# A change to a kernel

A Trainium2 kernel in raw Bass. Each change is traced through the code before it is run; then its result is given, and at the end why.

## The inputs

The reference program's inputs, by name, type and shape:

~~~text
x: float32 [3125, 128]
src: int32 [100000]
dst: int32 [100000]
L0_gnn_Wl0: float32 [128, 256]
L0_gnn_bl0: float32 [256]
L0_gnn_Wr0: float32 [128, 256]
L0_gnn_Wl1: float32 [256, 128]
L0_gnn_bl1: float32 [128]
L0_gnn_Wr1: float32 [256, 128]
L0_gnn_scale0: float32 []
L0_gnn_scale1: float32 []
L1_gnn_in_W: float32 [128, 128]
L1_gnn_in_b: float32 [128]
L1_gnn_dn_W: float32 [3, 128, 128]
L1_gnn_dn_b: float32 [3, 128]
L1_gnn_dn_g: float32 [3, 128]
L1_gnn_dn_beta: float32 [3, 128]
L1_gnn_pool_w: float32 [3, 128]
L1_gnn_bot_W: float32 [128, 128]
L1_gnn_bot_b: float32 [128]
L1_gnn_up_W: float32 [3, 256, 128]
L1_gnn_up_b: float32 [3, 128]
L1_gnn_up_g: float32 [3, 128]
L1_gnn_up_beta: float32 [3, 128]
L1_gnn_out_W: float32 [128, 128]
L1_gnn_out_b: float32 [128]
~~~

## The kernel

This version passes the check below. Parts that the changes do not touch are left out, as marked.

~~~python
from contextlib import ExitStack
import concourse.bass as bass
from concourse import mybir
ALU = mybir.AluOpType
ACT = mybir.ActivationFunctionType
AX = mybir.AxisListType
F32 = mybir.dt.float32
F16 = mybir.dt.float16
BF16 = mybir.dt.bfloat16
FP8 = mybir.dt.float8e4
I32 = mybir.dt.int32
U32 = mybir.dt.uint32
# ... lines 13 to 66 left out
PACKINGS = 2
LEVEL_TILES = tuple(-(-n // P) for n in LAYOUT_NODES)
# ... lines 69 to 127 left out
def gnn_kernel(nc, a, out):
    with ExitStack() as ctx:
# ... lines 130 to 295 left out
        psum = ctx.enter_context(nc.psum_tensor("psum", [P, 8, 512], F32))
# ... lines 297 to 397 left out
        act_turned = sem("act_turned")
# ... lines 399 to 406 left out
        skip_kept = sem("skip_kept")
        skip_hi = sem("skip_hi")
        skip_lo = sem("skip_lo")
        skip_summed = sem("skip_summed")
# ... lines 411 to 423 left out
        skip_out = gen_used = sem("skip_out_or_gen_used")
# ... lines 425 to 468 left out
        SKIP_OUT = (3, 4, 8, 11, 12)
        SKIP_GROUPS = [len((threes if lv == 0 else fours)(LEVEL_TILES[lv])) for lv in range(PACKINGS)]
# ... lines 471 to 772 left out
        def _(dve):
# ... lines 774 to 1381 left out
            def unet(add_x, scale_rows):
# ... lines 1383 to 1394 left out
                def turn(level):
                    for u in range(1, turns(level), 2):
                        e, k, bank, to, source = turn_unit(level, u)
                        if level == 1 and u in (len(half_units(1)), len(half_units(1)) + 1):
                            dve.wait_ge(skip_out, SKIP_OUT[2])
# ... lines 1400 to 1404 left out
                def pick(level):
# ... lines 1406 to 1424 left out
                    if level == 0:
# ... lines 1426 to 1429 left out
                        dve.wait_ge(score_ready, SKIP_GROUPS[0])
# ... lines 1431 to 1587 left out
                for i, (kind, level, slot, slots, norm) in enumerate(CONVS):
# ... lines 1589 to 1631 left out
                    if i == SKIP_CONV[1]:
                        dve.wait_ge(skip_out, SKIP_OUT[4])
# ... lines 1634 to 1695 left out
        def _(act):
# ... lines 1697 to 1834 left out
            with act.If(general < 1):
# ... lines 1836 to 1888 left out
                def keep_skip():
                    for g, (t0, n) in enumerate(fours(LEVEL_TILES[1])):
                        act.wait_ge(skip_turned, before(SKIP_GROUPS, 1) + g + 1)
                        copy(skip_raw[:, t0 * P:(t0 + n) * P], psum[:, 6 + g % 2, 0:n * P]).then_inc(skip_kept, 1)
                def skip_high(level):
                    for g, (t0, n) in enumerate(threes(LEVEL_TILES[level])):
                        act.wait_ge(*((score_ready, g + 1) if level == 0 else (skip_kept, SKIP_GROUPS[1])))
# ... lines 1896 to 1898 left out
                def take_skip(p):
# ... lines 1900 to 1902 left out
                    for b in range(b0, b1):
                        c0, width = SKIP_BLOCKS[level][b]
                        copy(to[:, c0:c0 + width], psum[:, bank + b - b0, 0:width], scale=unfit[:, SKIP_CONV[level]:SKIP_CONV[level] + 1]).then_inc(skip_out, 1)
                normed = 0
                for i, (kind, level, slot, slots, norm) in enumerate(CONVS):
                    n_tiles = LEVEL_TILES[level]
                    x, agg = level_x[level], level_agg[kind, level]
                    if i in POOLED:
# ... lines 1911 to 1922 left out
                        for u in range(0, turns(below) if below < PACKINGS else 0, 2):
                            e, k, bank, to, source = turn_unit(below, u)
                            if u in (len(half_units(below)), len(half_units(below)) + 1):
                                if below == 0:
                                    take_skip(1)
                                else:
                                    copy(skip_total[0][:, 0:4 * BLOCK], skip_stage).then_inc(skip_out, 1)
# ... lines 1930 to 2002 left out
        def input_bound(pe, i, bank, rows=None):
# ... lines 2004 to 2012 left out
        def _(pe):
# ... lines 2014 to 2359 left out
                                    last = pe.matmul(psum[:, g, (t - t0) * P:(t - t0 + 1) * P], nodes_t[:, t * P:(t + 1) * P],
                                                     weights[:, slot, :], start=True, stop=True)
                                last.then_inc(hw_ready, 1)
                        pe.wait_ge(tie_ready, level)
                        tied = pe.value_load(tie[0:1, 0:1], min_val=0, max_val=1)
                        with pe.If(tied > 0):
                            rounds = [n for _, steps in tie_keys(level - 1) for n in [FAN] * len(steps) + [2]]
                            for r, n in enumerate(rounds):
                                pe.wait_ge(tie_in[level - 1], r + 1)
                                pe.matmul(psum[:, 7, 0:n], ones[:], search[:, 16:16 + n], start=True, stop=True).then_inc(tie_out[level - 1], 1)
                        degree_sums(level)
                        turn_degrees(level)
                    if i in UNSCALED:
                        n = UNSCALED.index(i)
                        pe.wait_ge(abs_ready, 2 + n)
                        input_bound(pe, i, 7).then_inc(bound_ready, 1)
                        fit_row(pe, len(CONVS) - len(UNSCALED) + n)
                    pe.wait_ge(dkrows_ready, max(c[1] for c in CONVS[:i + 1]) + 1)
                    if kind == "up":
                        up += 1
                        pe.wait_ge(xs_in, DMA * up)
                    pe.wait_ge(weights_fit, len(CONVS) - len(UNSCALED) + sum(u <= i for u in UNSCALED))
                    inputs = [nodes_t, skip_t][:slots]
                    waited = [not rest]
                    def products(g):
                        t0, n = GROUPS4[g]
                        if g >= 4:
                            pe.wait_ge(lo_ready, TILES * i + 4 * (g - 3))
                        for t in range(t0, t0 + n):
                            if t * P == HALF and not waited[0]:
                                pe.wait_ge(xt_ready, i)
                                waited[0] = True
                            for k, x in enumerate(inputs):
                                last = pe.matmul(psum[:, 4 + g % 4, (t - t0) * P:(t - t0 + 1) * P], x[:, t * P:(t + 1) * P],
                                                 weights[:, slot + k, :], start=(k == 0), stop=(k == slots - 1))
                        last.then_inc(hw_ready, 1)
                    if i not in POOLED:
                        for g in range(3):
                            products(g)
                    aggregate(FIRST_UNIT + i, lambda t, k: parts0[:, t, k, :], lo_ready, TILES * i + 1,
                              None if i in POOLED else products)
                pe.wait_ge(xt_ready, len(CONVS))
                for g, (t0, n) in enumerate(GROUPS4):
                    for t in range(t0, t0 + n):
                        last = pe.transpose(psum[:, g, (t - t0) * P:(t - t0 + 1) * P], agg_t[:, t * P:(t + 1) * P], ident[:])
                    last.then_inc(final_turned, 1)
            def skip_rows():
                slot = CONVS[SKIP_CONV[1]][2] + 1
                for g, (t0, n) in enumerate(fours(LEVEL_TILES[1])):
                    if g >= 2:
                        pe.wait_ge(skip_kept, g - 1)
                    for t in range(t0, t0 + n):
                        last = pe.matmul(psum[:, 6 + g % 2, (t - t0) * P:(t - t0 + 1) * P], level_x[1][:, t * P:(t + 1) * P],
                                         weights[:, slot, :], start=True, stop=True)
                    last.then_inc(skip_turned, 1)
            def scored_rows(below, made_by):
                for g, (t0, n) in enumerate(threes(LEVEL_TILES[below])):
                    if g >= SCORE_RING and below == 0:
                        pe.wait_ge(skip_lo, 3 * (g - SCORE_RING + 1))
                    elif g >= RING and below > 0:
                        pe.wait_ge(node_rows_out, before(L_RAW, below) + g - RING + 1)
                    for t in range(t0, t0 + n):
                        pe.wait_ge(xt_ready, x_arrived(made_by, t))
                        last = pe.matmul(scored_group(below, g, n)[:, t - t0, :], level_x[below][:, t * P:(t + 1) * P], scored[:, below, :],
                                         start=True, stop=True)
                    last.then_inc(skip_turned if below == 0 else hw_kept, 1)
            def skip_sums(p, n0, n1):
                level, b0, b1, bank = SKIP_PASSES[p]
                blocks = b1 - b0
                for n in range(n0, n1):
                    t, rest = divmod(n, 2 * blocks)
                    k, b = divmod(rest, blocks)
                    if rest == 0:
                        pe.wait_ge(skip_lo, before(LEVEL_TILES, level) + t + 1)
                    c0, width = SKIP_BLOCKS[level][b0 + b]
                    rows = adj[:, t * PAD + c0:t * PAD + c0 + width] if level == 0 else packed_adj[1][:, t, c0:c0 + width]
                    last = pe.matmul(psum[:, bank + b, 0:width], skip_parts[level][:, t, k, :], rows,
                                     start=(t == 0 and k == 0), stop=(t == LEVEL_TILES[level] - 1 and k == 1))
                if n1 == skip_sizes(p):
                    last.then_inc(skip_summed, 1)
# ... lines 2440 to 2445 stand in the diff
                tied = pe.value_load(tie[0:1, 0:1], min_val=0, max_val=1)
                with pe.If(tied > 0):
                    ties = 0
                    for n in [2] + [n for _, steps in tie_keys(below) for n in [FAN] * len(steps) + [2]]:
                        ties += 1
                        pe.wait_ge(tie_in[below], ties)
                        pe.matmul(psum[:, 7, 0:n], ones[:], search[:, 16:16 + n], start=True, stop=True).then_inc(tie_out[below], 1)
                    for part in again:
                        ties += 1
                        pe.wait_ge(tie_in[below], ties)
                        part().then_inc(tie_out[below], 1)
            def pack(level, below, b_tiles, n_tiles, groups):
                skips = (0, 2)[below]
                def tile_sums():
                    return pe.matmul(psum[0:b_tiles, 6, 64:64 + P], kept16[:, 0:b_tiles], ones_h[:], start=True, stop=True)
                def ranks():
                    pe.matmul(psum[:, 6, 32:32 + b_tiles], lower_h[:], kept16[:, 0:b_tiles], start=True, stop=False)
                    return pe.matmul(psum[:, 6, 32:32 + b_tiles], tile_counts[0:b_tiles, :], lower_h[0:b_tiles, 0:b_tiles], start=False, stop=True)
                pe.wait_ge(node_rows_out, before(L_RAW, level))
                tile_sums().then_inc(tile_counted, 1)
                skip_sums(skips, SKIP_PICK[below][0], SKIP_PICK[below][1])
                pe.wait_ge(counts_out, level)
                ranks().then_inc(ranks_ready, 1)
                skip_sums(skips, SKIP_PICK[below][1], SKIP_PICK[below][2])
                settle(below, (tile_sums, ranks))
                skip_sums(skips, SKIP_PICK[below][2], SKIP_PICK[below][3])
                pe.wait_ge(node_rows_out, before(L_RAW, level))
                picks = r34(picks_at[below], -(-b_tiles // 2) * P).bitcast(F16).rearrange("p (t n i) -> p t n i", n=P, i=2)
                for k, (t0, t1) in enumerate(pick_parts(below)):
                    pe.wait_ge(picks_ready, before([2] * PACKINGS, below) + k + 1)
                    for t in range(2 * t0, min(2 * t1, b_tiles)):
                        last = pe.matmul(psum[:, 6, 0:n_tiles], picks[:, t // 2, :, t % 2], found[:, t, 1, 0:n_tiles],
                                         start=(t == 0), stop=(t == b_tiles - 1))
# ... lines 2479 to 2484 stand in the diff
                    pe.wait_ge(dve_turned, before(DVE_TURNS, below) + done // 2)
                    if n == 0:
                        pe.wait_ge(nodes_known, level)
                        if below == 1:
                            pe.wait_ge(skip_kept, SKIP_GROUPS[1])
                    for m in range(n_tiles):
                        last = pe.matmul(psum[:, 6, 64 + n:65 + n], packed_adj[level][:, m, n * P:(n + 1) * P],
                                         ones_col[:] if m < n_tiles - 1 else last_real[:, below:level],
                                         start=(m == 0), stop=(m == n_tiles - 1))
                    return last
                for u in range(turns(below)):
                    e, k, bank, _, _ = turn_unit(below, u)
                    if u == len(halves):
                        pe.wait_ge(nodes_known, level)
                        if below == 0:
# ... lines 2500 to 2505 stand in the diff
                        pe.wait_ge(dve_turned, k - TURN_BANKS + 1)
                    if e == 0 and u // 2 < TURN_BANKS:
                        pe.wait_ge(skip_out, (0 if below == 0 else SKIP_OUT[1]) + bank + 1)
                    if u < len(halves):
                        g, d0, count, m_at, n = halves[u]
                        m0 = store_groups(below)[g][0] + m_at
                        pe.wait_ge(src_gathered[g], src_arrived(below, g))
                        for d in range(d0, d0 + count):
                            for m in range(m0, m0 + n):
                                at = ((d - d0) * n + m - m0) * P
                                last = pe.matmul(psum[:, bank, at:at + P], src_block(below, m).bitcast(FP8)[:, d * P:(d + 1) * P], ident_h[:],
# ... lines 2517 to 2522 stand in the diff
                        m0, count = groups[g]
                        for m in range(m0, m0 + count):
                            last = pe.matmul(psum[:, bank, (m - m0) * P:(m - m0 + 1) * P], dst_block(below, n).bitcast(FP8)[:, m * P:(m + 1) * P],
                                             ident_h[:], start=True, stop=True)
                    last.then_inc(act_turn_done if e == 0 else dve_turn_done, 1)
                sum_degrees(n_tiles - 2)
                sum_degrees(n_tiles - 1).then_inc(packed_deg, 1)
            def turn_rows(n):
                pe.wait_ge(sums_out, before(C_BLOCKS, 8) + PASSES[0][n][1])
                for g in range(*OUT_GROUPS[n]):
                    if g >= OUT_BANKS:
                        pe.wait_ge(final_ready, g - OUT_BANKS + 1)
                    t0, n = GROUPS4[g]
                    for t in range(t0, t0 + n):
                        last = pe.transpose(psum[:, g % OUT_BANKS, (t - t0) * P:(t - t0 + 1) * P], agg_t[:, t * P:(t + 1) * P], ident[:])
                    last.then_inc(final_turned, 1)
            def spin(count):
                for n in range(count):
                    pe.matmul(psum[:, 7, 32:32 + BLOCK], ident_h[:], adj[:, 0:BLOCK], start=True, stop=True)
            def unet():
                totals = 0
                fits = FITS
                SPINS = {2: 20, 3: 18, 4: 16, 6: 16, 7: 22, 8: 20}
                DEGREE_SPINS = {2: 12, 3: 14, 4: 14}
                for i, (kind, level, slot, slots, norm) in enumerate(CONVS):
                    n_tiles, here = LEVEL_TILES[level], level_parts[level]
                    groups = fours(n_tiles)
                    whole = before(C_X, i)
                    if i == 0:
                        pe.wait_ge(more_consts, 8)
                    else:
                        if i in SPINS:
                            pe.wait_ge(sums_out, before(C_BLOCKS, i))
                            spin(SPINS[i])
                        elif i == LATE_SKIP_AT:
                            skip_sums(4, 0, LATE_SKIP)
                        pe.wait_ge(xt_ready, x_arrived(i - 1, 0))
                    if i in POOLED:
                        below = level - 1
                        b_tiles, x = LEVEL_TILES[below], level_x[below]
                        pe.wait_ge(weights_fit, FITS + 1)
                        scored_rows(below, i - 1)
                        skips, done = (0, 2, 3)[below], SKIP_AHEAD[below]
                        skip_sums(skips, 0, done)
                        for r in range(2 * len(WHOLE_STEPS)):
                            totals += 1
                            pe.wait_ge(totals_in, totals)
                            pe.matmul(psum[:, 7, 0:FAN], ones[:], search[:, 16:16 + FAN], start=True, stop=True).then_inc(totals_out, 1)
                            skip_sums(skips, done, SKIP_ROUNDS[below][r])
                            done = SKIP_ROUNDS[below][r]
                            for g in RAW_AT.get(r, ()) if below == 0 else ():
                                t0, m = fours(b_tiles)[g]
                                if g < RAW_RING:
                                    pe.wait_ge(skip_lo, min(3 * (SCORE_RING + g + 1), TILES))
                                else:
                                    pe.wait_ge(node_rows_out, g - RAW_RING + 1)
                                for t in range(t0, t0 + m):
                                    last = pe.matmul(psum[:, 3 + g % RAW_RING, (t - t0) * P:(t - t0 + 1) * P], x[:, t * P:(t + 1) * P],
                                                     weights[:, slot, :], start=True, stop=True)
                                last.then_inc(hw_kept, 1)
                        if below == PACKINGS:
                            skip_sums(skips, done, skip_sizes(3))
                            pe.wait_ge(skip_out, SKIP_OUT[3])
                        else:
                            skip_sums(skips, done, SKIP_PICK[below][0])
                        pe.wait_ge(kept_ready, level + 1)
                        if below == PACKINGS:
                            pe.wait_ge(node_rows_out, before(L_RAW, level))
                            def packed_sums():
                                for d in range(n_tiles):
                                    for t in range(n_tiles):
                                        last = pe.matmul(psum[:, 6, 64 + d:65 + d], packed_adj[level][:, t, d * P:(d + 1) * P], kept16[:, t:t + 1],
                                                         start=(t == 0), stop=(t == n_tiles - 1))
                                return last
                            packed_sums().then_inc(packed_deg, 1)
                            settle(below, (packed_sums,))
                        else:
                            pack(level, below, b_tiles, n_tiles, groups)
                        spin(DEGREE_SPINS[i])
                    if i == LATE_SKIP_AT:
# ... lines 2603 to 2713 left out
~~~

## The check

Each version is built for the chip and then run in the instruction-level simulator with its race detector on. The run must end, and the outputs must be finite and agree with the reference within bounds. A version can fail by a data race, a semaphore race, a deadlock, NaN or inf, wrong values, a read of memory that it has not written, or a refusal by the build. The simulator fills memory that was never written with NaN and refuses most reads of bytes that still belong to an earlier tile.

## Change 1, to the kernel above

~~~diff
--- before.py
+++ after.py
@@ -2440,6 +2440,7 @@
             SKIP_AHEAD = (30, 22, 20)
             SKIP_ROUNDS = ((36, 41, 46, 51, 56, 57, 62, 67), (28, 34, 40, 46, 52, 58, 64, 70), (26, 32, 38, 44, 50, 56, 62, 68))
             SKIP_PICK = ((70, 72, 77, 86), (73, 75, 78, 86))
+            GATHER_SPINS, ROW_SPINS = (36, 40), (16, 26)
             RAW_AT = {1: (0,), 3: (1,), 4: (2,), 5: (3, 4), 6: (5,), 7: (6,)}
             def settle(below, again):
                 pe.wait_ge(tie_ready, below + 1)
@@ -2479,6 +2480,7 @@
                 last.then_inc(nodes_found, 1)
                 halves = half_units(below)
                 skip_sums(skips, SKIP_PICK[below][3], skip_sizes(skips))
+                spin(GATHER_SPINS[below])
                 def sum_degrees(n):
                     done = len(halves) + (n + 1) * len(groups)
                     pe.wait_ge(act_turned, before(ACT_TURNS, below) + (done + 1) // 2)
@@ -2500,6 +2502,8 @@
                             skip_sums(1, 0, skip_sizes(1))
                         else:
                             skip_rows()
+                            pe.wait_ge(skip_kept, SKIP_GROUPS[1])
+                            spin(ROW_SPINS[1])
                     if k >= TURN_BANKS and e == 0:
                         pe.wait_ge(act_turned, k - TURN_BANKS + 1)
                     elif k >= TURN_BANKS:
@@ -2517,6 +2521,9 @@
                                                  start=True, stop=True)
                     else:
                         n, g = full_units(below)[u - len(halves)]
+                        if below == 0 and g == 0 and n in (1, 2, 3):
+                            pe.wait_ge(skip_out, SKIP_OUT[1])
+                            spin(ROW_SPINS[0])
                         if g == 0 and n >= 2:
                             sum_degrees(n - 2)
                         pe.wait_ge(rows_gathered[n // 2], rows_arrived(below, n // 2))
~~~

### Trace

1. Hunk by hunk.
 - Hunk 1 defines `GATHER_SPINS, ROW_SPINS = (36, 40), (16, 26)`.
 - Hunk 2 adds `spin(GATHER_SPINS[below])` in `pack`, after the last `skip_sums(skips, ...)`. It touches PSUM bank 7, columns from 32, and reads `ident_h` and `adj[:, 0:BLOCK]`.
 - Hunk 3 adds, for below 1 at `u == len(halves)`, `pe.wait_ge(skip_kept, SKIP_GROUPS[1])` and 26 spins.
 - Hunk 4 adds, for below 0 at g 0 of n 1, 2, 3, `pe.wait_ge(skip_out, SKIP_OUT[1])` and 16 spins each.

2. Names and operands. The tuples stand beside `SKIP_PICK`, which `pack` already reads. `spin` is defined before `unet` calls `pack`. Its matmul form already runs as `spin(DEGREE_SPINS[i])`, with a PSUM output and SBUF operands. `ident_h` is read by the turn matmuls. For below 0, `skip_sums(1, ...)` reads level-0 `adj` after the gather spins, and pass 0 read it before, so its bytes are live. At below 1 `adj` is read again by `spin(DEGREE_SPINS[i])` directly after. No new unwritten read appears.

3. Does a spin's `start=True` destroy an open sum? By the Trainium skill's PSUM page, `first_mm` clears the written bits of its whole bank in the quadrants it writes, and bank 7 is the only bank spun on. Degree sums and the picks product are in bank 6. Turn units below `TURN_BANKS` wait for `skip_out` at `bank + 1`, which fits pass 0 with three blocks in banks 0 to 2. Pass 1 runs entirely at `u == len(halves)`, `skip_sums(1, 0, skip_sizes(1))`, with no spin between its matmuls. No sum is open across a spin in bank 7.

4. Gather spins: does another engine still read bank 7? Earlier users include the totals products and the `settle` products, `psum[:, 7, 0:n]`. After the totals products PE waits `kept_ready` and, after the `settle` products, for the picks product, `picks_ready`, one wait per part. The picks follow from the selection those totals and ties decide. The DVE lines of `pick` are left out, but PE has received both handoffs before the spins. `nodes_found` concerns bank 6. No overlap is shown.

5. Below 1 row spins. `skip_rows` writes `psum[:, 6 + g % 2, ...]`, so odd groups fill bank 7; ACT reads them in `keep_skip` and increments `skip_kept` once per group. The PSUM page warns that a write against a read in the same bank and quadrant is a collision, even at different columns. The spin needs every copy done: `pe.wait_ge(skip_kept, SKIP_GROUPS[1])` is the full group count, `len(fours(LEVEL_TILES[1]))`. That closes the collision.

6. Could that wait hang, since it formerly came only in `sum_degrees(0)` at n = 2? The call of `keep_skip` is not printed. `SKIP_OUT` steps 3, 1, 4, with one increment of the 4 from the `skip_total` copy, so pass 2 has three blocks. `SKIP_PICK[1][3]` is 86, so 6 matmuls per tile gives at least 15 tiles and at least four groups. Inside `skip_rows`, g = 2 waits for `skip_kept` 1, g = 3 for 2. ACT must therefore already be inside `keep_skip` while PE is still in `skip_rows`. The ACT loop has only its own `skip_turned` wait, and PE issues the last `skip_turned` increment before the new wait. The last copy is reached without any full unit, so no cycle forms.

7. Below 0 row spins. Full units run n outer, g inner, as `done = len(halves) + (n + 1) * len(groups)` shows. PE issues pass 1 at `u == len(halves)`, then n = 0's groups, then at n = 1 waits `skip_out >= 4`. ACT visits even u and calls `take_skip(1)` when u is `len(halves)` or `len(halves) + 1`, exactly one of which is even, at the head of that turn. Preceding turns are half units, already issued, and pass 1 is already summed. Increments 1 to 3 come from pass 0, the fourth from pass 1. The wait completes; at n = 2 and 3 it is already met.

8. Which bank does pass 1 use? `SKIP_PASSES` is not printed. If it is 7, the wait for 4 covers ACT's read, since the fourth increment is attached to that copy. If it is another bank, the spin does not touch it. Either way bank 7 has no reader at n = 1, 2, 3: turn units use `bank`, and degree sums use 6.

9. Semaphores. No increment is added or removed. Both waits are lower bounds on counts made by ACT copies; later `skip_out` increments only raise them. `sum_degrees(0)` repeats the `skip_kept` wait, now already met. Consecutive spins rewrite one range on one engine, where the PSUM page says matmuls land in issue order.

10. Weighing. The riskiest access is the below 1 spin into bank 7 after `skip_rows`; the full-count `skip_kept` wait closes it, and the existing `g - 1` waits show the wait can be met. The unseen parts include the DVE readers of bank 7 before the gather spins. The spins' results are never read. The forecast is a pass.

Verdict before the run: it passes the check (chance of passing: 86 in 100).

### Result

The version passed the check. It also gave the right result on a Trainium2 chip.

## Why change 1 passed

A near version failed with a data race:

~~~text
PsumBankConflict: PSUM bank conflict (core 0): PE WRITE(psum) and the earlier Activation READ(psum) both use PSUM bank 7, partitions 0-31, and nothing orders them: the earlier instruction is Activation instruction #631 and engine PE is only synchronized with Activation instructions through #630.
Prior Instruction I-8660 : ACT Activation wait:S[skip_summed]>=2 out=[dt.float32@region34_set+12352:[[12800, 128], [1, 448]]] in=[dt.float32@psum_set+3584:[[4096, 128], [1, 448]], 0, dt.float32@unfit_set+7:[[9, 128], [1, 1]], 0] func=ActivationFunctionType.Copy  update:S[skip_out_or_gen_used]++1
[cut]
~~~

From that version to this one:

~~~diff
--- before.py
+++ after.py
@@ -2523,4 +2523,5 @@
                         n, g = full_units(below)[u - len(halves)]
                         if below == 0 and g == 0 and n in (1, 2, 3):
+                            pe.wait_ge(skip_out, SKIP_OUT[1])
                             spin(ROW_SPINS[0])
                         if g == 0 and n >= 2:
~~~

The weakest place is the below 0 spins inside the full units. `spin` writes `psum[:, 7, 32:32 + BLOCK]`, and ACT reads bank 7 in `take_skip(1)`: the message's Activation waits for `skip_summed` 2 and reads `psum_set+3584`, which is 7 × 512, over 448 columns. It increments `skip_out`.

The near version differs only by lacking `pe.wait_ge(skip_out, SKIP_OUT[1])`. Its message says PE was synchronized with Activation only through #630, while the read is #631, so that read and a PE write to bank 7 had no order. The PE write is likely the first of these spins; the message does not name it.

With `SKIP_OUT = (3, 4, 8, 11, 12)`, pass 0 gives three increments and pass 1 the fourth. The wait for 4 is met only when the bank 7 copy completes. It can be met, because PE issues `skip_sums(1, 0, skip_sizes(1))` first, at `u == len(halves)`.

The deciding rule is in the message and the PSUM page: two engines on one bank and quadrant must be ordered, even at different columns. The below 1 spins have the same kind of guard in `pe.wait_ge(skip_kept, SKIP_GROUPS[1])`; its removal was not run.

The trace in hindsight. The forecast was right. Steps 7 and 8 decided it: the wait for 4 includes the copy of pass 1. Step 8 left the bank open because `SKIP_PASSES` is not printed; the message fixes it as 7, the branch in which "the wait for 4 covers ACT's read". Step 10 ranked the below 1 spin as riskiest, while the near failure was at below 0, which steps 7 and 8 had closed. The recount of 3, 1, 4 from `SKIP_OUT` agrees.

Step 6 is wrong on one count: it takes 86 / 6 as a bound on the tiles of level 1. Pass 2 is issued before `skip_rows`, while `skip_high(1)` waits for `skip_kept` at `SKIP_GROUPS[1]`, which only the copies of `skip_rows` can raise, so pass 2 cannot be a level 1 pass and 86 / 6 says nothing about `LEVEL_TILES[1]`. Its argument on the hang needs only a third group in `skip_rows`, and the printed lines do not give that number.

Step 4 rests on left-out DVE lines for readers of bank 7, and step 8 on the unprinted `turn_unit` for the turn banks; step 6 does not see where `keep_skip` is called. The simulator pass shows no race and no hang there.

To carry over. When filler matmuls into a PSUM bank are added on PE, find every other engine's pending read of that bank, and check that a wait before the filler covers the last such read and can be met from what PE has already issued.
